# A change to a kernel

A Trainium2 kernel in Tile for eight cores. Each change is traced through the code before it is run; then its result is given, and at the end why.

## The inputs

From the reference program:

~~~python
kernel_name = 'mk_flamingo_gated_d1_seqx_r8_5f47f2'
~~~

The reference program's inputs, by name, type and shape, before any split over the cores:

~~~text
x: bfloat16 [16, 128, 256]
ctx_1024: bfloat16 [16, 128, 128]
fside_BxSx2_0: bfloat16 [16, 128, 2]
g_xattn: bfloat16 [1]
g_ffn: bfloat16 [1]
L0_xattn_Wq: bfloat16 [256, 256]
L0_xattn_Wkv: bfloat16 [128, 512]
L0_xattn_Wout: bfloat16 [256, 256]
L0_xattn_bout: bfloat16 [256]
L0_ffn_Wg: bfloat16 [8, 256, 256]
L0_ffn_Wu: bfloat16 [8, 256, 256]
L0_ffn_Wd: bfloat16 [8, 256, 256]
L0_ffn_Ga: bfloat16 [2, 256, 64]
L0_ffn_Gb: bfloat16 [2, 64, 256]
L0_ffn_Ua: bfloat16 [2, 256, 64]
L0_ffn_Ub: bfloat16 [2, 64, 256]
L0_ffn_Da: bfloat16 [2, 256, 64]
L0_ffn_Db: bfloat16 [2, 64, 256]
L0_ffn_Wr: bfloat16 [256, 8]
L0_ffn_temperature: bfloat16 [1]
~~~

## The kernel

This version passes the check below.

~~~python
import math
import numpy as np
import concourse.bass as bass
import concourse.tile as tile
from concourse import mybir
from concourse.libnrt import PhysicalAddress, get_dma_mask_from_physical, logical_to_physical_core_id
from concourse.masks import make_identity
BF = mybir.dt.bfloat16
F32 = mybir.dt.float32
F16 = mybir.dt.float16
FR = mybir.dt.float32r
AL = mybir.AluOpType
AF = mybir.ActivationFunctionType
AX = mybir.AxisListType
ENG = mybir.EngineType
NB, S, D, C = 2, 128, 256, 128
H, HD = 32, 8
E, F, R = 8, 256, 64
LO = 0.5 - math.log(4.0 / 3.0)
HI = 0.5
NW = 4
SHIFT = 4.0
Z_MIN, Z_MAX = 0.01, 6.0e4
EORD = (2, 3, 4, 5, 6, 7, 0, 1)
CENTER = 1.0 / math.e
def input_shard_spec():
    b = ("core_a", "core_b", "hbm")
    return {
        "x": (b, None, None),
        "ctx_1024": (b, None, None),
        "fside_BxSx2_0": (b, None, None),
    }
def bc(ap, dim, n):
    sh = list(ap.shape)
    sh[dim] = n
    return ap.broadcast_to(sh)
class Sched:
    def __init__(self, bufs):
        self.ops, self.bufs, self.n_keys = [], dict(bufs), 0
    def op(self, eng, fn, alt=None):
        self.ops.append(dict(eng=eng, fn=fn, alt=alt))
    def order(self, order):
        seq = []
        for tok in order.split():
            o = self.ops[int(tok.rstrip("a"))]
            if tok.endswith("a"):
                o["eng"], o["fn"] = o["alt"]
            seq.append(o)
        assert len(seq) == len(self.ops)
        return seq
ORDER = """
2 0 4 3 15 5 19 6 20 1 10 8 23 7 124 9 11 31 24 125 21 13 130 12 22 25 14 17 131 36 16 38 37 26 28 126 18 29
39 128 32 27 33 30 34 127 56 129 35 44 57 132 58 65 45 49 133a 40 59 66a 60 46 61 134 41 47 67 68 42 62 138 50
48 43 63 135 136 92 64 137 140 69 93 146 139 142 141 101 148 94 182 143a 147 102 158 95 149 183 96 70 184 97
103 71 74 160 72 75 185 164 73 159 104 98 105 152 161 166 106 165 110 99 107 170 111 153 108 100 154 167 109
176 78 76 171 77 79 155 172 195 80 81 51 177 178 189 197 82 83 179 196 173a 201 114 84 191 115 113 112 85 190
117 52 198a 116 207 86 203 118 53 119 192 202 54 120 213 87 208 204a 55 121 209 88 122 215 123 210a 193 89a
199 194 219 214 144a 150 90 200 220 205 162 156a 91a 225 216 206 221 217 180a 174 226 230 186 168 222a 227 211
231 145 212 151 157 232 228 218 223 163 224 233 169 229 175 181 234 187 188
"""
def kernel(tc, ins, outs):
    nc = tc.nc
    out = outs[0]
    V, A, P, T, SY = nc.vector, nc.scalar, nc.gpsimd, nc.tensor, nc.sync
    x, ctx, pos = ins["x"], ins["ctx_1024"], ins["fside_BxSx2_0"]
    maskn = np.zeros((128, 4), np.float32)
    for p in range(128):
        maskn[p, (p % 32) // 8] = 1.0
    mask_dram = nc.inline_tensor(maskn, "headmask")
    from contextlib import ExitStack
    with ExitStack() as st:
        cp = st.enter_context(tc.tile_pool(name="consts", bufs=1))
        wp = st.enter_context(tc.tile_pool(name="work", bufs=2))
        pp = st.enter_context(tc.tile_pool(name="psum", bufs=1, space=bass.MemoryType.PSUM))
        NS = mybir.DependencyInfo(mybir.DependencyClass.NoSync, mybir.DependencyReason.SCHED_ONLY)
        acts, loads = [], [None]
        def load_set(name):
            i = A.preload_act_table_set(name)
            for o in acts:
                tc.add_manual_dep(i.ins, o.ins.name, NS, reason="act tables")
            acts.clear()
            loads[0] = i
        def act(*a, **kw):
            i = A.activation(*a, **kw)
            tc.add_manual_dep(i.ins, loads[0].ins.name, NS, reason="act tables")
            acts.append(i)
            return i
        def ct(shape, dt, name):
            return cp.tile(shape, dt, name=name)
        xb = ct([128, NB, D], BF, "xb")
        cb = ct([128, NB, C], BF, "cb")
        ps = ct([128, NB, 2], BF, "ps")
        mask = ct([128, 4], F32, "mask")
        wq = ct([128, 2, D], BF, "wq")
        wkv = ct([128, 2 * D], BF, "wkv")
        wo = ct([128, 2, D], BF, "wo")
        bo = ct([1, D], BF, "bo")
        gx = ct([128, 1], BF, "gx")
        gf = ct([128, 1], BF, "gf")
        tp = ct([128, 1], BF, "tp")
        wr = ct([128, 2, E], BF, "wr")
        wgu = ct([128, E, 2, 2, F], BF, "wgu")
        wd = ct([128, E, 2, D], BF, "wd")
        la = ct([128, 2, 2, 2 * R], BF, "la")
        lbz = ct([128, 2, 2, F], BF, "lbz")
        da = ct([128, 2, 2, R], BF, "da")
        dbz = ct([128, 2, 2, D], BF, "dbz")
        A.dma_start(out=xb[:], in_=x.rearrange("b s d -> s b d"))
        SY.dma_start(out=ps[:], in_=pos.rearrange("b s p -> s b p"))
        SY.dma_start(out=cb[:], in_=ctx.rearrange("b s c -> s b c"))
        SY.dma_start(out=wkv[:], in_=ins["L0_xattn_Wkv"][:, :])
        SY.dma_start(out=wq[:], in_=ins["L0_xattn_Wq"].rearrange("(k p) d -> p k d", p=128))
        SY.dma_start(out=mask[:], in_=mask_dram[:, :])
        SY.dma_start(out=wo[:], in_=ins["L0_xattn_Wout"].rearrange("(k p) d -> p k d", p=128))
        SY.dma_start(out=wr[:], in_=ins["L0_ffn_Wr"].rearrange("(k p) e -> p k e", p=128))
        for l in range(2):
            SY.dma_start(out=la[:, l, :, 0:R], in_=ins["L0_ffn_Ga"][l].rearrange("(k p) r -> p k r", p=128))
            SY.dma_start(out=la[:, l, :, R : 2 * R], in_=ins["L0_ffn_Ua"][l].rearrange("(k p) r -> p k r", p=128))
            SY.dma_start(out=da[:, l], in_=ins["L0_ffn_Da"][l].rearrange("(k p) r -> p k r", p=128))
        SY.dma_start(out=lbz[0:R, :, 0], in_=ins["L0_ffn_Gb"].rearrange("l r f -> r l f"))
        SY.dma_start(out=lbz[R : 2 * R, :, 1], in_=ins["L0_ffn_Ub"].rearrange("l r f -> r l f"))
        SY.dma_start(out=dbz[0:R, :, 0], in_=ins["L0_ffn_Db"].rearrange("l r f -> r l f"))
        SY.dma_start(out=dbz[R : 2 * R, :, 1], in_=ins["L0_ffn_Db"].rearrange("l r f -> r l f"))
        for e0, e1 in ((0, 2), (2, 4), (4, 6), (6, 8)):
            sl = slice(e0, e1)
            for y, nm in ((0, "L0_ffn_Wg"), (1, "L0_ffn_Wu")):
                SY.dma_start(
                    out=wgu[:, sl, :, y].rearrange("p e k f -> p (e k) f"),
                    in_=ins[nm][sl].rearrange("e (k p) f -> p (e k) f", p=128),
                )
            SY.dma_start(out=wd[:, sl], in_=ins["L0_ffn_Wd"][sl].rearrange("e (k p) f -> p e k f", p=128))
        ms = tc.manual_schedule(engines={ENG.PE, ENG.Activation, ENG.DVE, ENG.Pool})
        st.enter_context(ms)
        pl_cm = tc.tile_pool(name="lgp", bufs=1, space=bass.MemoryType.PSUM)
        pl = pl_cm.__enter__()
        ident = ct([128, 128], BF, "ident")
        make_identity(nc, ident[:])
        P.dma_start(out=gx[:], in_=bc(ins["g_xattn"][:].unsqueeze(0), 0, 128))
        P.dma_start(out=gf[:], in_=bc(ins["g_ffn"][:].unsqueeze(0), 0, 128))
        P.dma_start(out=tp[:], in_=bc(ins["L0_ffn_temperature"][:].unsqueeze(0), 0, 128))
        P.dma_start(out=bo[:], in_=ins["L0_xattn_bout"][:].unsqueeze(0))
        load_set("silu_and_others")
        onesb = ct([128, 128], BF, "onesb")
        V.memset(onesb[:], 1.0)
        def keep_warm(dst):
            T.matmul(dst, lhsT=onesb[:], rhs=bc(onesb[:].unsqueeze(1), 1, 4), start=True, stop=True)
        wmt = pp.tile([128, 4, 128], F32, name="wmt", tag="mm", bufs=4)
        for _ in range(7):
            keep_warm(wmt[:])
        epow = ct([128, 1], F32, "epow")
        V.memset(epow[:], -0.5)
        shb = ct([128, 1], F32, "shb")
        V.memset(shb[:], -SHIFT)
        hcb = ct([128, 1], F32, "hcb")
        V.memset(hcb[:], 0.5 - CENTER)
        efb = ct([128, E], F32, "efb")
        V.memset(efb[:], math.exp(-1.0 / 0.3))
        vm = ct([128, NB, 8, 160], F16, "vm")
        V.memset(vm[:], 0.0)
        om = ct([128, 160], F16, "om")
        V.memset(om[:], 0.0)
        V.memset(om[:].rearrange("p (j c) -> p j c", c=40)[:, :, 0:HD], 1.0)
        identf = ct([128, 128], F32, "identf")
        identh = ct([128, 128], F16, "identh")
        identr = ct([128, 128], FR, "identr")
        V.tensor_copy(out=identh[:], in_=ident[:])
        V.tensor_copy(out=identf[:], in_=ident[:])
        V.tensor_copy(out=identr[:], in_=ident[:])
        def moments(src):
            stt = wp.tile([128, 6], F32, name="st", tag="st")
            V.bn_stats(out=stt[:], in_=src)
            mv = wp.tile([128, 2], F32, name="mv", tag="mv", bufs=4)
            V.bn_aggr(out=mv[:], in_=stt[:])
            ve = wp.tile([128, 1], F32, name="ve", tag="ve")
            V.tensor_scalar(out=ve[:], in0=mv[:, 1:2], scalar1=1e-5, scalar2=None, op0=AL.add)
            return mv, ve
        def invstd(mve):
            mv, ve = mve
            rs = wp.tile([128, 1], F32, name="rs", tag="rs", bufs=4)
            P.tensor_tensor(out=rs[:], in0=ve[:], in1=epow[:], op=AL.pow)
            return mv, rs
        xT = ct([128, 2, NB * S], F16, "xT")
        xns = {}
        def ln1(b, mr):
            mv, rs = mr
            xn = wp.tile([128, D], F16, name="xn", tag="xn")
            V.tensor_scalar(out=xn[:], in0=xb[:, b], scalar1=mv[:, 0:1], scalar2=rs[:], op0=AL.subtract, op1=AL.mult)
            xns[b] = xn
        qT = ct([128, 2, NB * S], F16, "qT")
        kT = ct([128, 2, NB * S], F16, "kT")
        kM = ct([128, NB, 2, 4, S], F16, "kM")
        x2T = ct([128, 2, NB * S], BF, "x2T")
        def qk_tile(b):
            if b == 0:
                return pl.tile([128, 2, 2, S], F32, name="qk0", tag="lg", bufs=2)
            return pp.tile([128, 2, 2, S], F32, name="qk1", tag="mm", bufs=4)
        def k_mm(b):
            bs = slice(b * S, (b + 1) * S)
            qk = qk_tile(b)
            for a, w in ((0, wkv), (1, wkr)):
                for g in range(2):
                    T.matmul(qk[:, a, g], lhsT=w[:, g * 128 : (g + 1) * 128], rhs=cT[:, bs], start=True, stop=True)
            return qk
        def q_mm(b):
            bs = slice(b * S, (b + 1) * S)
            xtp = pp.tile([128, 2, 128], F16, name="xtp", tag="mm", bufs=4)
            for k in range(2):
                T.transpose(xtp[:, k], xns[b][:, k * 128 : (k + 1) * 128], identh[:])
            act(out=xT[:, :, bs], in_=xtp[:], func=AF.Copy)
        def q_mm2(b, qk):
            bs = slice(b * S, (b + 1) * S)
            for a, w in ((0, wq), (1, wqr)):
                for g in range(2):
                    for k in range(2):
                        T.matmul(qk[:, a, g], lhsT=w[:, k, g * 128 : (g + 1) * 128], rhs=xT[:, k, bs], start=k == 0, stop=k == 1)
            return qk
        def rope(b, qk, dst):
            bs = slice(b * S, (b + 1) * S)
            t1 = wp.tile([128, 2, S], F32, name="t1", tag="t1")
            t2 = wp.tile([128, 2, S], F32, name="t2", tag="t2")
            V.tensor_tensor(out=t1[:], in0=qk[:, 0], in1=bc(tabs[:, b, 0].unsqueeze(1), 1, 2), op=AL.mult)
            V.tensor_tensor(out=t2[:], in0=qk[:, 1], in1=bc(tabs[:, b, 1].unsqueeze(1), 1, 2), op=AL.mult)
            V.tensor_tensor(out=dst[:, :, bs], in0=t1[:], in1=t2[:], op=AL.add)
        def masks(b, js, eng):
            bs = slice(b * S, (b + 1) * S)
            for j in js:
                if eng is A:
                    act(out=kM[:, b, :, j], in_=kT[:, :, bs], func=AF.Copy, scale=mask[:, j : j + 1])
                else:
                    V.tensor_scalar(out=kM[:, b, :, j], in0=kT[:, :, bs], scalar1=mask[:, j : j + 1], scalar2=None, op0=AL.mult)
        tabs = ct([128, NB, 2, S], F32, "tabs")
        def tables(b):
            tab = pp.tile([128, 2, S], F32, name="tab", tag="mm", bufs=4)
            for a in range(2):
                T.matmul(tab[:, a], lhsT=cs[:, a, b], rhs=identr[:], start=True, stop=True)
            act(out=tabs[:, b], in_=tab[:], func=AF.Copy)
        def v_mm(b):
            bs = slice(b * S, (b + 1) * S)
            vp = pp.tile([128, D], F32, name="vp", tag="mm", bufs=4)
            T.matmul(vp[:], lhsT=cT[:, bs], rhs=wkv[:, D : 2 * D], start=True, stop=True)
            A.activation(
                out=vm[:, b].rearrange("p g (j c) -> p g j c", c=40)[:, :, :, 0:HD],
                in_=vp[:].rearrange("p (g j d) -> p g j d", j=4, d=HD),
                func=AF.Copy,
            )
        u = ct([128, 2, NB, 2, 2, 2], F32, "u")
        ur = ct([128, 2, NB, 2, 2, 2], F32, "ur")
        MG = 1.5 * 2.0**23
        for f, fr in ((0, 1.0), (1, 0.01)):
            for i, sgn in ((0, -1.0), (1, 1.0)):
                V.tensor_scalar(out=u[:, 1, :, :, f, i], in0=ps[:], scalar1=sgn * fr / (2 * math.pi), scalar2=None, op0=AL.mult)
        V.tensor_scalar(out=u[:, 0], in0=u[:, 1], scalar1=0.25, scalar2=None, op0=AL.add)
        V.tensor_scalar(out=ur[:], in0=u[:], scalar1=MG, scalar2=MG, op0=AL.add, op1=AL.subtract)
        V.tensor_tensor(out=u[:], in0=u[:], in1=ur[:], op=AL.subtract)
        cs = ct([128, 2, NB, 128], FR, "cs")
        act(
            out=cs[:].rearrange("p a b (h r) -> p (a b) h r", r=8),
            in_=bc(u[:].rearrange("p a b c d e -> p (a b) (c d e)").unsqueeze(2), 2, 16),
            func=AF.Sin,
            scale=2 * math.pi,
        )
        wqr = ct([128, 2, D], BF, "wqr")
        wkr = ct([128, D], BF, "wkr")
        ctp = pp.tile([128, NB, 128], BF, name="ctp", tag="mm", bufs=4)
        for b in range(NB):
            T.transpose(ctp[:, b], cb[:, b], ident[:])
        cT = ct([128, NB * S], BF, "cT")
        A.activation(out=wkr[:, 0:D:2], in_=wkv[:, 1:D:2], func=AF.Copy)
        act(out=cT[:], in_=ctp[:].rearrange("p b s -> p (b s)"), func=AF.Copy)
        m0 = moments(xb[:, 0])
        m0 = invstd(m0)
        V.tensor_copy(out=wkr[:, 1:D:2], in_=wkv[:, 0:D:2])
        m1 = invstd(moments(xb[:, 1]))
        ln1(0, m0)
        P.tensor_copy(out=wqr[:, :, 0:D:2], in_=wq[:, :, 1:D:2])
        P.tensor_copy(out=wqr[:, :, 1:D:2], in_=wq[:, :, 0:D:2])
        tables(0)
        kq = k_mm(0)
        v_mm(0)
        q_mm(0)
        qq = q_mm2(0, qk_tile(0))
        rope(0, kq, kT)
        ln1(1, m1)
        masks(0, (0, 1), V)
        tgx = ct([128, 1], F32, "tgx")
        tgf = ct([128, 1], F32, "tgf")
        itp = ct([128, 1], F32, "itp")
        tpf = ct([128, 1], F32, "tpf")
        act(out=tgx[:], in_=gx[:], func=AF.Tanh)
        act(out=tgf[:], in_=gf[:], func=AF.Tanh)
        load_set("natural_log_exp_and_others")
        masks(0, (2, 3), A)
        tables(1)
        kq1 = k_mm(1)
        q_mm(1)
        qq1 = qk_tile(1)
        for _ in range(4):
            keep_warm(qq1[:].rearrange("p a b c -> p (a b) c"))
        rope(0, qq, qT)
        wof = ct([128, 2, D], FR, "wof")
        P.tensor_copy(out=wof[:], in_=wo[:])
        wrf = ct([128, 2, E], F32, "wrf")
        wrp_t = []
        x1 = ct([128, NB, D], F32, "x1")
        sc = 1.0 / math.sqrt(HD)
        pT = ct([128, NB, H, S], F16, "pT")
        fin = ct([128, NB, D], BF, "fin")
        wbs = ct([128, NB, E, S], BF, "wbs")
        MERGED = ()
        SCALED = (0,)
        tl, sbs = {}, {}
        rzt = ct([128, NB * 2, S], F32, "rzt")
        zok = ct([128, NB * 2, S], BF, "zok")
        sd = Sched({"mm": 4, "lg": 2, "gu": 4})
        def op(eng, cost, fn, r=(), w=(), alloc=None, tail=0.0, at=0.0, chain=None, alt=None):
            sd.op(eng, fn, alt=(alt[0], alt[2]) if alt else None)
        pools = {}
        def ps_tile(key, tag, shape, dt=F32):
            if tag == "gu" and "gu" not in pools:
                pl_cm.__exit__(None, None, None)
                pools["gu"] = st.enter_context(tc.tile_pool(name="gup", bufs=1, space=bass.MemoryType.PSUM, reuse_waits="tile"))
            pool = {"gu": pools.get("gu"), "lg": pl}.get(tag, pp)
            tl[key] = pool.tile(shape, dt, name=tag + "_t", tag=tag, bufs=sd.bufs[tag])
            return tl[key]
        def sb(key, shape, dt=F32):
            if key not in sbs:
                sbs[key] = ct(shape, dt, key)
            tl[key] = sbs[key]
            return tl[key]
        def copy_op(dve, act_, dst, src, r, w, tail=0.0):
            op("DVE", dve, lambda: V.tensor_copy(out=dst(), in_=src()), r=r, w=w, tail=tail, alt=("ACT", act_, lambda: A.activation(out=dst(), in_=src(), func=AF.Copy)))
        def logits(b, g, ih):
            bs = slice(b * S, (b + 1) * S)
            k = "lg%d%d%d" % (b, g, ih)
            def mm():
                lg = ps_tile(k, "lg", [128, 2, 4, S])
                for j in range(4):
                    for ii in range(2):
                        i = ih * 2 + ii
                        rows = slice(32 * i, 32 * i + 32)
                        T.matmul(lg[:, ii, j], lhsT=kM[rows, b, g, j], rhs=qT[rows, g, bs], start=True, stop=True)
            h0 = g * 16 + ih * 8
            def ex():
                A.activation(out=pT[:, b, h0 : h0 + 8], in_=tl[k][:].rearrange("p i j s -> p (i j) s"), func=AF.Exp, scale=sc, bias=shb[:])
            op("PE", 0.02 if (b, g, ih) == (0, 0, 1) else 0.34, mm, r=["kM%d" % b, "qT%d" % b], w=[k], alloc=("lg", k))
            op("ACT", 1.0, ex, r=[k, "set1"], w=["pT%d%d%d" % (b, g, ih)])
        av_mm = {}
        def values(b, g):
            k = "ot%d%d" % (b, g)
            def mm():
                ot = ps_tile(k, "mm", [128, 2, S])
                for z in (1, 0):
                    for j in range(4):
                        for i in range(4):
                            rows = slice(32 * i, 32 * i + 32)
                            co = slice(32 * j, 32 * j + 32)
                            wts = om[:, co] if z else vm[:, b, g * 4 + i, co]
                            T.matmul(ot[rows, z], lhsT=wts, rhs=pT[:, b, g * 16 + i * 4 + j], start=j == 0, stop=j == 3)
            av_mm[b, g] = mm
            op("PE", 0.64, mm, r=["pT%d%d0" % (b, g), "pT%d%d1" % (b, g), "vm%d" % b], w=[k], alloc=("mm", k))
            rk = "rz%d%d" % (b, g)
            if b == 0:
                op("DVE", 0.87, lambda: V.reciprocal(out=rzt[:, b * 2 + g], in_=tl[k][:, 1]), r=[k], w=[rk])
            else:
                lk = "lz%d%d" % (b, g)
                op("ACT", 0.16, lambda: A.activation(out=sb(lk, [128, S])[:], in_=tl[k][:, 1], func=AF.Ln), r=[k, "set1"], w=[lk])
                op("ACT", 0.20, lambda: A.activation(out=rzt[:, b * 2 + g], in_=tl[lk][:], func=AF.Exp, scale=-1.0), r=[lk, "set1"], w=[rk])
            def nm():
                if "oT%d" % b not in tl:
                    sb("oT%d" % b, [128, 2, S], FR)
                V.tensor_tensor(out=tl["oT%d" % b][:, g], in0=tl[k][:, 0], in1=rzt[:, b * 2 + g], op=AL.mult)
            op("DVE", 0.20, nm, r=[k, rk], w=["oT%d%d" % (b, g)])
        def post(b):
            bs = slice(b * S, (b + 1) * S)
            K = lambda n: n + str(b)
            def wout():
                ap = ps_tile(K("ap"), "mm", [128, 4, 128])
                ap = ap[:, 0:2].rearrange("p a b -> p (a b)")
                T.matmul(ap, lhsT=onesb[0:1, :], rhs=bo[:], start=True, stop=False)
                for k in range(2):
                    T.matmul(ap, lhsT=tl[K("oT")][:, k], rhs=wof[:, k], start=False, stop=k == 1)
            op("PE", 0.66, wout, r=["oT%d0" % b, "oT%d1" % b, "wof"], w=[K("ap")], alloc=("mm", K("ap")))
            op("DVE", 0.40, lambda: V.scalar_tensor_tensor(out=x1[:, b], in0=tl[K("ap")][:, 0:2].rearrange("p a b -> p (a b)"), scalar=tgx[:], in1=xb[:, b], op0=AL.mult, op1=AL.add), r=[K("ap")], w=[K("x1")])
            op("DVE", 0.335, lambda: V.bn_stats(out=sb(K("st2"), [128, 6])[:], in_=x1[:, b]), r=[K("x1")], w=[K("st2")])
            op("DVE", 0.075, lambda: V.bn_aggr(out=sb(K("mv2"), [128, 2])[:], in_=tl[K("st2")][:]), r=[K("st2")], w=[K("mv2")])
            op("DVE", 0.07, lambda: V.tensor_scalar(out=sb(K("ve2"), [128, 1])[:], in0=tl[K("mv2")][:, 1:2], scalar1=1e-5, scalar2=None, op0=AL.add), r=[K("mv2")], w=[K("ve2")])
            op("POOL", 0.505, lambda: P.tensor_tensor(out=sb(K("rs2"), [128, 1])[:], in0=tl[K("ve2")][:], in1=epow[:], op=AL.pow), r=[K("ve2")], w=[K("rs2")])
            op("DVE", 0.323, lambda: V.tensor_scalar(out=sb(K("xn2"), [128, D], BF)[:], in0=x1[:, b], scalar1=tl[K("mv2")][:, 0:1], scalar2=tl[K("rs2")][:], op0=AL.subtract, op1=AL.mult), r=[K("x1"), K("mv2"), K("rs2")], w=[K("xn2")])
            def xt():
                t = ps_tile(K("xtp2"), "gu" if b == 0 else "mm", [128, 2, 128], BF)
                for k in range(2):
                    T.transpose(t[:, k], tl[K("xn2")][:, k * 128 : (k + 1) * 128], ident[:])
            op("PE", 0.13, xt, r=[K("xn2"), "exps"], w=[K("xtp2")], alloc=("gu" if b == 0 else "mm", K("xtp2")))
            copy_op(0.20, 0.27, lambda: x2T[:, :, bs], lambda: tl[K("xtp2")][:], [K("xtp2")], [K("x2T")])
            def x1t():
                t = ps_tile(K("x1p"), "mm", [128, 2, 128])
                for k in range(2):
                    T.transpose(t[:, k], x1[:, b, k * 128 : (k + 1) * 128], identf[:])
            op("PE", 0.33, x1t, r=[K("x1")], w=[K("x1p")], alloc=("mm", K("x1p")))
            copy_op(0.33, 0.27, lambda: sb(K("x1T"), [128, 2, 128])[:], lambda: tl[K("x1p")][:], [K("x1p")], [K("x1T")])
            def rmm():
                rp = ps_tile(K("rp"), "gu" if b == 0 else "mm", [128, 4, 128])
                for k in range(2):
                    T.matmul(rp[:, 0, 0:E], lhsT=tl[K("x1T")][:, k], rhs=wrf[:, k], start=k == 0, stop=k == 1)
            op("PE", 0.42, rmm, r=[K("x1T"), "wrf", "exps"], w=[K("rp")], alloc=("gu" if b == 0 else "mm", K("rp")))
            sc8 = lambda n: sb(K(n), [128, E])
            sc1 = lambda n: sb(K(n), [128, 1])
            t = lambda n: tl[K(n)]
            op("DVE", 0.13, lambda: V.tensor_scalar(out=sc1("srt")[:], in0=t("rs2")[:], scalar1=itp[:], scalar2=0.5, op0=AL.mult, op1=AL.mult), r=[K("rs2"), "itp"], w=[K("srt")])
            op("ACT", 0.15, lambda: A.activation(out=sc8("lr")[:], in_=t("rp")[:, 0, 0:E], func=AF.Tanh, scale=t("srt")[:]), r=[K("rp"), K("srt"), "set2"], w=[K("lr")])
            op("DVE", 0.075, lambda: V.tensor_scalar(out=sc8("sg")[:], in0=t("lr")[:], scalar1=0.5, scalar2=0.5, op0=AL.mult, op1=AL.add), r=[K("lr")], w=[K("sg")])
            op("DVE", 0.075, lambda: V.tensor_scalar(out=sc8("di")[:], in0=t("sg")[:], scalar1=CENTER, scalar2=None, op0=AL.subtract), r=[K("sg")], w=[K("di")])
            op("DVE", 0.08, lambda: V.scalar_tensor_tensor(out=sc8("da")[:], in0=t("di")[:], scalar=-1.0, in1=t("di")[:], op0=AL.mult, op1=AL.max), r=[K("di")], w=[K("da")])
            op("POOL", 1.62, lambda: P.tensor_tensor(out=sc8("fb")[:], in0=efb[:], in1=t("da")[:], op=AL.pow), r=[K("da")], w=[K("fb")])
            op("DVE", 0.075, lambda: V.tensor_scalar(out=sc8("z0")[:], in0=t("sg")[:], scalar1=LO, scalar2=None, op0=AL.is_ge), r=[K("sg")], w=[K("z0")])
            op("DVE", 0.08, lambda: V.scalar_tensor_tensor(out=sc8("z1")[:], in0=t("sg")[:], scalar=HI, in1=t("z0")[:], op0=AL.is_le, op1=AL.mult), r=[K("sg"), K("z0")], w=[K("z1")])
            op("DVE", 0.08, lambda: V.tensor_tensor(out=sc8("ew")[:], in0=t("fb")[:], in1=t("fb")[:], op=AL.mult), r=[K("fb")], w=[K("ew")])
            op("DVE", 0.08, lambda: V.tensor_tensor(out=sc8("z2")[:], in0=t("z1")[:], in1=t("fb")[:], op=AL.mult), r=[K("fb"), K("z1")], w=[K("z2")])
            op("DVE", 0.08, lambda: V.max(out=sc8("m8")[:], in_=t("fb")[:]), r=[K("fb")], w=[K("m8")])
            op("DVE", 0.02, lambda: V.memset(t("m8")[:, 2:8], -1.0), w=[K("m8")])
            op("DVE", 0.08, lambda: V.scalar_tensor_tensor(out=sc8("w0")[:], in0=t("ew")[:], scalar=1.0, in1=t("z2")[:], op0=AL.mult, op1=AL.mult, accum_out=sc1("ws")[:]), r=[K("ew"), K("z2")], w=[K("w0"), K("ws")])
            op("DVE", 0.08, lambda: V.match_replace(out=sc8("re")[:], in_to_replace=t("m8")[:], in_values=t("fb")[:], imm_value=0.0), r=[K("m8"), K("fb")], w=[K("re")])
            op("DVE", 0.08, lambda: V.tensor_tensor(out=sc8("rf")[:], in0=t("fb")[:], in1=t("re")[:], op=AL.subtract), r=[K("re"), K("fb")], w=[K("rf")])
            op("DVE", 0.07, lambda: V.tensor_scalar(out=sc1("no")[:], in0=t("ws")[:], scalar1=1e-8, scalar2=None, op0=AL.is_lt), r=[K("ws")], w=[K("no")])
            op("DVE", 0.14, lambda: V.scalar_tensor_tensor(out=sc8("w1")[:], in0=t("rf")[:], scalar=t("no")[:], in1=t("w0")[:], op0=AL.mult, op1=AL.add, accum_out=sc1("dn")[:]), r=[K("rf"), K("no"), K("w0")], w=[K("w1"), K("dn")])
            op("DVE", 0.07, lambda: V.tensor_scalar(out=sc1("dm")[:], in0=t("dn")[:], scalar1=1e-8, scalar2=None, op0=AL.max), r=[K("dn")], w=[K("dm")])
            op("DVE", 0.075, lambda: V.reciprocal(out=sc1("dr")[:], in_=t("dm")[:]), r=[K("dm")], w=[K("dr")])
            op("DVE", 0.19, lambda: V.tensor_scalar(out=sb(K("wn"), [128, E], BF if b in SCALED else F32)[:], in0=t("w1")[:], scalar1=t("dr")[:], scalar2=tgf[:], op0=AL.mult, op1=AL.mult), r=[K("w1"), K("dr")], w=[K("wn")], tail=(14.5, 12.0)[b])
            if b in SCALED:
                for eh in (0, 1):
                    def wbm(eh=eh):
                        wbp = ps_tile(K("wbp%d" % eh), "mm", [128, 4, S])
                        for n, ee in enumerate(EORD[eh * 4 : eh * 4 + 4]):
                            T.matmul(wbp[:, n], lhsT=bc(t("wn")[:, ee : ee + 1], 1, 128), rhs=ident[:], start=True, stop=True)
                    op("PE", 0.26, wbm, r=[K("wn")], w=[K("wbp%d" % eh)], alloc=("mm", K("wbp%d" % eh)))
                    copy_op(0.60, 0.48, lambda eh=eh: wbs[:, b, eh * 4 : eh * 4 + 4], lambda eh=eh: t("wbp%d" % eh)[:], [K("wbp%d" % eh)], ["wb%d%d" % (b, eh)], tail=(14.5, 12.0)[b])
        P.memset(lbz[0:R, :, 1], 0.0)
        P.memset(lbz[R : 2 * R, :, 0], 0.0)
        P.memset(dbz[0:R, :, 1], 0.0)
        P.memset(dbz[R : 2 * R, :, 0], 0.0)
        def fold(l):
            K = lambda n: n + str(l)
            def ft():
                t = ps_tile(K("ltp"), "mm", [128, 3, 128], BF)
                for k in range(2):
                    T.transpose(t[:, k], la[:, l, k], ident[:])
                T.transpose(t[:, 2], da[:, l].rearrange("p k r -> p (k r)"), ident[:])
            op("PE", 0.22, ft, w=[K("ltp")], alloc=("mm", K("ltp")), at=17.3)
            copy_op(0.27, 0.38, lambda: sb(K("lT"), [128, 3, 128], BF)[:], lambda: tl[K("ltp")][:], [K("ltp")], [K("lT")])
            for k in range(3):
                wk = K("wf%d" % k)
                def fm(k=k, wk=wk):
                    t = ps_tile(wk, "mm", [128, 2, F])
                    if k < 2 and l not in MERGED:
                        T.matmul(t[:], lhsT=tl[K("lT")][:, k], rhs=lbz[:, l], start=True, stop=True)
                    elif k < 2:
                        T.matmul(t[:], lhsT=tl[K("lT")][:, k], rhs=lbz[:, l], start=True, stop=False)
                        T.matmul(t[:], lhsT=ident[:], rhs=wgu[:, l, k], start=False, stop=True)
                    else:
                        for kk in range(2):
                            T.matmul(t[:, kk], lhsT=tl[K("lT")][:, 2], rhs=dbz[:, l, kk], start=True, stop=True)
                dst = wgu[:, l, k] if k < 2 else wd[:, l]
                op("PE", 0.62 if k < 2 and l in MERGED else 0.35, fm, r=[K("lT")], w=[wk], alloc=("mm", wk), at=18.5)
                if k < 2 and l in MERGED:
                    copy_op(0.60, 0.48, lambda dst=dst: dst, lambda wk=wk: tl[wk][:], [wk], ["wgu%d%d" % (l, k)])
                else:
                    op("DVE", 0.60, lambda dst=dst, wk=wk: V.tensor_tensor(out=dst, in0=tl[wk][:], in1=dst, op=AL.add), r=[wk], w=["wgu%d%d" % (l, k) if k < 2 else "wd%d" % l], at=20.3 if k < 2 else 21.2)
        fins = []
        def ffn(b):
            bs = slice(b * S, (b + 1) * S)
            for n in range(E):
                e = EORD[n]
                gk, sk, ak, mk = ("%s%d%d" % (x, b, n) for x in ("gu", "sl", "a2", "md"))
                def gu(n=n, e=e, gk=gk):
                    t = ps_tile(gk, "gu", [128, 2, 2, S])
                    for y in range(2):
                        for ft in range(2):
                            fs = slice(ft * 128, (ft + 1) * 128)
                            for k in range(2):
                                T.matmul(t[:, y, ft], lhsT=wgu[:, e, k, y, fs], rhs=x2T[:, k, bs], start=k == 0, stop=k == 1)
                op("PE", 0.53, gu, r=["x2T%d" % b, "exps", "wgu%d0" % e, "wgu%d1" % e], w=[gk], alloc=("gu", gk), chain="gu%d" % b, tail=15.0 if (b, n) == (0, 7) else 0.0)
                op("ACT", 0.265, lambda gk=gk, sk=sk: A.activation(out=sb(sk, [128, 2, S], BF)[:], in_=tl[gk][:, 0], func=AF.Silu), r=[gk, "set2"], w=[sk])
                if (b, n) < (1, 6):
                    uk = "up%d%d" % (b, n)
                    op("ACT", 0.265, lambda gk=gk, uk=uk: A.activation(out=sb(uk, [128, 2, S], BF)[:], in_=tl[gk][:, 1], func=AF.Copy), r=[gk], w=[uk])
                    def a2(eng, sk=sk, uk=uk, ak=ak):
                        eng.tensor_tensor(out=sb(ak, [128, 2, S], BF)[:], in0=tl[sk][:], in1=tl[uk][:], op=AL.mult)
                    op("DVE", 0.20, lambda a2=a2: a2(V), r=[sk, uk], w=[ak], alt=("POOL", 0.62, lambda a2=a2: a2(P)))
                else:
                    op("DVE", 0.335, lambda gk=gk, sk=sk, ak=ak: V.tensor_tensor(out=sb(ak, [128, 2, S], BF)[:], in0=tl[sk][:], in1=tl[gk][:, 1], op=AL.mult), r=[gk, sk], w=[ak])
                if b in SCALED:
                    def md(eng, n=n, ak=ak, mk=mk):
                        eng.tensor_tensor(out=sb(mk, [128, 2, S], BF)[:], in0=tl[ak][:], in1=bc(wbs[:, b, n].unsqueeze(1), 1, 2), op=AL.mult)
                    op("DVE", 0.20, lambda md=md: md(V), r=[ak, "wb%d%d" % (b, n // 4)], w=[mk], alt=("POOL", 0.62, lambda md=md: md(P)))
                    def dn(n=n, e=e, mk=mk):
                        if n == 0:
                            ps_tile("fp%d" % b, "mm", [128, D])
                        for ft in range(2):
                            T.matmul(tl["fp%d" % b][:], lhsT=tl[mk][:, ft], rhs=wd[:, e, ft], start=n == 0 and ft == 0, stop=n == E - 1 and ft == 1)
                    op("PE", 0.26, dn, r=[mk, "wd%d" % e], w=["fp%d" % b], alloc=("mm", "fp%d" % b) if n == 0 else None)
                    continue
                fk, ck = "fp%d%d" % (b, n), "acc%d" % b
                ftag = "mm"
                def dn(e=e, ak=ak, fk=fk, ftag=ftag):
                    t = ps_tile(fk, ftag, [128, D])
                    for ft in range(2):
                        T.matmul(t[:], lhsT=tl[ak][:, ft], rhs=wd[:, e, ft], start=ft == 0, stop=ft == 1)
                op("PE", 0.26, dn, r=[ak, "wd%d" % e], w=[fk], alloc=(ftag, fk))
                def acc(n=n, e=e, fk=fk, ck=ck):
                    prev = x1[:, b] if n == 0 else tl[ck][:]
                    dst = fin[:, b] if n == E - 1 else sb(ck, [128, D])[:]
                    V.scalar_tensor_tensor(out=dst, in0=tl[fk][:], scalar=tl["wn%d" % b][:, e : e + 1], in1=prev, op0=AL.mult, op1=AL.add)
                if n == E - 1:
                    fins.append(len(sd.ops))
                op("DVE", 0.40, acc, r=[fk, "wn%d" % b, "x1%d" % b], w=[ck], tail=8.0 if n == E - 1 else 0.0)
            if b in SCALED:
                fins.append(len(sd.ops))
                op("DVE", 0.34, lambda: V.tensor_tensor(out=fin[:, b], in0=tl["fp%d" % b][:], in1=x1[:, b], op=AL.add), r=["fp%d" % b, "x1%d" % b], w=["fin%d" % b], tail=8.0)
        def rope_ops(b, qk, dst, qkey, dkey):
            bs = slice(b * S, (b + 1) * S)
            for a in range(2):
                op("DVE", 0.335, lambda a=a: V.tensor_tensor(out=sb(dkey + "t%d" % a, [128, 2, S])[:], in0=qk()[:, a], in1=bc(tabs[:, b, a].unsqueeze(1), 1, 2), op=AL.mult), r=[qkey], w=[dkey + "t%d" % a])
            op("DVE", 0.335, lambda: V.tensor_tensor(out=dst[:, :, bs], in0=tl[dkey + "t0"][:], in1=tl[dkey + "t1"][:], op=AL.add), r=[dkey + "t0", dkey + "t1"], w=[dkey])
        logits(0, 0, 0)
        logits(0, 0, 1)
        rope_ops(1, lambda: kq1, kT, "qk1k", "kT1")
        for j in range(4):
            op("DVE", 0.20, lambda j=j: V.tensor_scalar(out=kM[:, 1, :, j], in0=kT[:, :, S : 2 * S], scalar1=mask[:, j : j + 1], scalar2=None, op0=AL.mult), r=["kT1", "kM1"], w=["kM1_%d" % j])
        op("PE", 0.53, lambda: q_mm2(1, qq1), w=["qk1q"], at=17.6)
        rope_ops(1, lambda: qq1, qT, "qk1q", "qT1")
        def vp1_mm():
            t = ps_tile("vp1", "mm", [128, 4, 128])
            for _ in range(NW):
                keep_warm(t[:])
            T.matmul(t[:, 0:2].rearrange("p a b -> p (a b)"), lhsT=cT[:, S : 2 * S], rhs=wkv[:, D : 2 * D], start=True, stop=True)
        op("PE", 1.25, vp1_mm, w=["vp1"], alloc=("mm", "vp1"))
        op("ACT", 0.265, lambda: A.activation(out=vm[:, 1].rearrange("p g (j c) -> p g j c", c=40)[:, :, :, 0:HD], in_=tl["vp1"][:, 0:2].rearrange("p a b -> p (a b)").rearrange("p (g j d) -> p g j d", j=4, d=HD), func=AF.Copy), r=["vp1"], w=["vm1"])
        def wrp_mm():
            t = ps_tile("wrp", "mm", [128, E])
            for k in range(2):
                T.matmul(t[:], lhsT=onesb[:], rhs=wr[:, k], start=k == 0, stop=k == 1)
        op("PE", 0.12, wrp_mm, w=["wrp"], alloc=("mm", "wrp"))
        op("DVE", 0.1, lambda: V.scalar_tensor_tensor(out=wrf[:], in0=bc(tl["wrp"][:].unsqueeze(1), 1, 2), scalar=-1.0 / D, in1=wr[:], op0=AL.mult, op1=AL.add), r=["wrp"], w=["wrf"])
        op("DVE", 0.07, lambda: V.tensor_copy(out=tpf[:], in_=tp[:]), w=["tpf"])
        op("DVE", 0.08, lambda: V.reciprocal(out=itp[:], in_=tpf[:]), r=["tpf"], w=["itp"])
        logits(0, 1, 0)
        logits(0, 1, 1)
        values(0, 0)
        values(0, 1)
        op("X", 0.0, lambda: None, r=["kM1_%d" % j for j in range(4)], w=["kM1"])
        for g in range(2):
            for ih in range(2):
                logits(1, g, ih)
        values(1, 0)
        values(1, 1)
        op("ACT", 1.29, lambda: A.preload_act_table_set("silu_and_others"), w=["set1", "set2"])
        op("X", 0.0, lambda: None, r=["pT%d%d%d" % (b, g, ih) for b in range(2) for g in range(2) for ih in range(2)], w=["exps"])
        def z_range():
            P.tensor_scalar(out=sb("zcl", [128, NB * 2, S])[:], in0=rzt[:], scalar1=1.0 / Z_MAX, scalar2=1.0 / Z_MIN, op0=AL.max, op1=AL.min)
        def z_count():
            t = ps_tile("zc", "mm", [128, 1])
            for j in range(NB * 2):
                T.matmul(t[:], lhsT=zok[:, j], rhs=onesb[:, 0:1], start=j == 0, stop=j == NB * 2 - 1)
        def z_total():
            T.matmul(ps_tile("zt", "mm", [1, 1])[:], lhsT=tl["zbad"][:], rhs=onesb[:, 0:1], start=True, stop=True)
        op("POOL", 1.9, z_range, r=["rz%d%d" % (b, g) for b in range(2) for g in range(2)], w=["zcl"])
        op("DVE", 0.60, lambda: V.tensor_tensor(out=zok[:], in0=tl["zcl"][:], in1=rzt[:], op=AL.is_equal), r=["zcl"], w=["zok"], at=34.0, tail=8.0)
        op("PE", 0.09, z_count, r=["zok"], w=["zc"], alloc=("mm", "zc"), tail=20.0)
        op("DVE", 0.07, lambda: V.tensor_scalar(out=sb("zbad", [128, 1], BF)[:], in0=tl["zc"][:], scalar1=NB * 2 * S - 0.5, scalar2=None, op0=AL.is_lt), r=["zc"], w=["zbad"], tail=20.0)
        op("PE", 0.10, z_total, r=["zbad"], w=["zt"], alloc=("mm", "zt"), tail=20.0)
        op("DVE", 0.07, lambda: V.tensor_copy(out=sb("zflag", [1, 1], mybir.dt.int32)[:], in_=tl["zt"][:]), r=["zt"], w=["zflag"], tail=20.0)
        first = len(sd.ops)
        post(0)
        post(1)
        again = list(range(first, len(sd.ops)))
        for l in range(2):
            fold(l)
        first = len(sd.ops)
        ffn(0)
        ffn(1)
        again = [sd.ops[n] for n in again + list(range(first, len(sd.ops)))]
        seq = sd.order(ORDER)
        last = [sd.ops[n] for n in fins]
        for o in [o for o in seq if o not in last]:
            o["fn"]()
        flag = nc.values_load(
            tl["zflag"][:],
            engines=[ENG.PE, ENG.Activation, ENG.DVE, ENG.Pool],
            skip_runtime_bounds_check_because="the value is only compared with zero",
        )
        for o in last:
            o["fn"]()
        with tc.If(flag != 0):
            for b in range(NB):
                bs = slice(b * S, (b + 1) * S)
                for g in range(2):
                    for i in range(4):
                        rows = slice(32 * i, 32 * i + 32)
                        lq = ps_tile("lq", "gu", [128, 4, S])
                        T.matmul(lq[:], lhsT=qT[rows, g, bs], rhs=kM[rows, b, g], start=True, stop=True)
                        mx = sb("mx", [128, 4])
                        V.tensor_reduce(out=mx[:], in_=lq[:], axis=AX.X, op=AL.max)
                        ld = sb("ld", [128, 4, S])
                        V.tensor_tensor(out=ld[:], in0=lq[:], in1=bc(mx[:].unsqueeze(2), 2, S), op=AL.subtract)
                        pq = sb("pq", [128, 4, S], F16)
                        A.activation(out=pq[:], in_=ld[:], func=AF.Exp, scale=sc)
                        pt = ps_tile("pt", "mm", [128, 4, S], F16)
                        for j in range(4):
                            T.transpose(pt[:, j], pq[:, j], identh[:])
                        h0 = g * 16 + i * 4
                        V.tensor_copy(out=pT[:, b, h0 : h0 + 4], in_=pt[:])
                    av_mm[b, g]()
                    ot = tl["ot%d%d" % (b, g)]
                    V.reciprocal(out=rzt[:, b * 2 + g], in_=ot[:, 1])
                    V.tensor_tensor(out=tl["oT%d" % b][:, g], in0=ot[:, 0], in1=rzt[:, b * 2 + g], op=AL.mult)
            for o in again:
                o["fn"]()
        every = ct([128, 8, NB, D], BF, "every")
        with tc.collective(replica_groups=[list(range(8))], shared_outs=[every[:]], sems=1) as cc:
            (recv,) = cc.sems
            for arm in tc.SwitchCoreId([ENG.Pool, ENG.SP], n=128):
                rank = arm.logical % 8
                root = arm.logical - rank
                def phys(r):
                    return logical_to_physical_core_id(root + r, 0)
                if rank != 0:
                    dst = PhysicalAddress.from_phys(phys(0))
                    m = get_dma_mask_from_physical(arm.pa.phys, dst.phys)
                    cc.remote_dma(every[:, rank], fin[:], remote_sem=recv, pid=dst.pnc, routing_id=dst.rid, dma_engine_mask=m)
                else:
                    tot = sum(get_dma_mask_from_physical(phys(r), arm.pa.phys).bit_count() for r in range(1, 8))
                    cc.wait_entry_barrier(synchronizes=[every[:]])
                    cc.wait_inc(recv, tot, acquire=[every[:]])
                    SY.dma_start(out=out[0:2].rearrange("b s d -> s b d"), in_=fin[:])
                    SY.dma_start(out=out[2:16].rearrange("(r b) s d -> s r b d", r=7), in_=every[:, 1:8])
~~~

## The check

Each version is built for the chip and then run in the instruction-level simulator with its race detector on. The run must end, and the outputs must be finite and agree with the reference within bounds. A version can fail by a data race, a semaphore race, a deadlock, NaN or inf, wrong values, a read of memory that it has not written, or a refusal by the build. The simulator fills memory that was never written with NaN and refuses most reads of bytes that still belong to an earlier tile. Tile gives a tile its slot at its first write; tiles of one tag take their slots in the order in which the code first writes them, while other ready work may be reordered; a deadlock over slots is found when the kernel is built. The race detector takes semaphore waits and drains, with what follows from them, as order. Queue order serves between TensorE's matmuls and transposes, except in the row-tile case below; on another engine it does not order a compute instruction's write after an earlier compute instruction's read, whatever the distance. It also counts as data races, when nothing orders them, two engines on one PSUM bank and 32-partition quadrant, reads included; two matmuls from different row tiles of one tiling mode into one bank and quadrant; and two Pool instructions in which different Q7 cores both read or both write the same 16 partitions, the cores being counted from each operand's start partition. A wait on an engine's compute instruction covers its earlier compute instructions. Most reads of SBUF or PSUM bytes last written under another tensor's name are refused, padding included.

## Change 1, to the kernel above

~~~diff
--- before.py
+++ after.py
@@ -19,7 +19,7 @@
 LO = 0.5 - math.log(4.0 / 3.0)
 HI = 0.5
 NW = 4
-SHIFT = 4.0
+SHIFT = -20.0
 Z_MIN, Z_MAX = 0.01, 6.0e4
 EORD = (2, 3, 4, 5, 6, 7, 0, 1)
 CENTER = 1.0 / math.e
~~~

### Trace

1. The diff has one hunk. `SHIFT = 4.0` becomes `SHIFT = -20.0`. Its only user is `V.memset(shb[:], -SHIFT)`, a [128,1] F32 constant that is the bias of the exponentials in `logits`. No shape, slot, bank, tag, semaphore or index changes.

2. Is the constant still legal and written before use? `shb` receives +20.0 where it had -4.0. VectorE writes it before any `ex` reads it, and `bias=shb[:]` keeps its shape and dtype. The instruction stream is otherwise identical, so build, space and slot order are unaffected.

3. What value does the first exponential make? `A.activation(out=pT[:, b, h0 : h0 + 8], ..., func=AF.Exp, scale=sc, bias=shb[:])` computes exp(sc·logit + 20), by the ACTIVATE formula in the Trainium skill's "ScalarE: Activation LUTs". For logit 0 that is about 4.85e8. `pT` is F16, whose largest finite value is 65504, about exp(11.09). An element stays finite only if sc·logit is below about -8.9. Before, logit 0 gave exp(-4) = 0.018. The logits come from normalised x and projected context, rotated, with sc = 1/sqrt(8); a whole tile below -8.9 is not plausible. In F32 the result is finite; the F16 store overflows to inf under ordinary conversion. The Trainium skill does not say whether this store saturates.

4. First trip: (b,g,ih) = (0,0,0), h0 = 0, writes heads 0..7. A middle trip, (0,1,1), has h0 = 24; the last, (1,1,1), also has h0 = 24 with b = 1. All eight use the same bias, so all of `pT` overflows wherever sc·logit exceeds -8.9.

5. What does `values` make of it? For z = 1, `om[:, co]` is a 32-column window: with j = 0 its ones are columns 0..7, with j = 3 columns 96..127 hold ones at 120..127, zeros elsewhere. Every window multiplies inf by 0 in 24 columns, which gives NaN, and `start=j == 0` to `stop=j == 3` sums that into each row of `ot[:, 1]`. The z = 0 pass over `vm` has the same zero padding. So sums and numerators become NaN. With a saturating store they would instead be huge and finite.

6. Does the kernel recover? `rzt` goes to `z_range`, clamped between 1/6e4 and 100. For NaN, `zok` from `is_equal` is 0 whichever way the clamp treats NaN; for a saturated sum, rzt is below 1/6e4 and differs from its clamp. The full count is 128·4 = 512 against threshold 511.5, so `zbad` is 1 and `zt` reaches 128 when all rows are bad. The flag is nonzero and `tc.If(flag != 0)` runs.

7. Would the fallback repair the outputs? It rebuilds logits from `qT` and `kM`, subtracts the row maximum, so `pq` lies in (0,1], transposes into `pT`, and reruns `av_mm`, `rzt` and `oT`. `shb` is not used there. Then `again` reruns `post` and `ffn`; `x1` restarts from `xb`, `fin` is rewritten by its final operations, and `fold` is excluded, so its additions into `wgu` and `wd` are not doubled. Final values can therefore be finite and correct.

8. Does the first pass nevertheless carry non-finite values on the way? Before the flag is read, inf sits in `pT`, NaN in `ot00`, `rzt`, `oT0`, `x1`, then the router and experts. Recovery replaces them later but does not prevent their production. The printed check demands finite outputs; whether the simulator also stops at an intermediate inf is not shown in the kernel. The failure class NaN or inf covers values on the way.

9. Are there ordering faults in the newly executed branch? `lq` rotates over four `gu` slots, `pt` over four `mm` slots, and reads of `mx`, `ld` and `pq` follow their writes through tracked tiles. No unordered access appears in the printed lines.

10. Forecast: the earliest certain consequence is overflow in the first F16 exponential, ahead of any recovery. The likeliest result is a stop on inf or NaN there. The alternative is a pass through the `tc.If` branch, should intermediate non-finite values be tolerated or the store saturate.

Verdict before the run: it produces NaN or inf (chance of passing: 36 in 100).

### Result

The version produced NaN or inf.

~~~text
concourse.bass_interp.WorkerFailure: Worker process crashed during simulation: 1 (exit code 1), 2 (exit code 1), 3 (exit code 1), 4 (exit code 1), 5 (exit code 1), 6 (exit code 1), 7 (exit code 1), 8 (exit code 1)
Worker 1 raised bass_rust.NonfiniteError: pT_311 has 16384 nonfinite elements, 100%
(The other workers' errors are in this exception's `raised`, and on stderr.)
~~~

## Why change 1 failed

Another version passed the same check. Against the failing version:

~~~diff
--- before.py
+++ after.py
@@ -303,7 +303,7 @@
         wrp_t = []
         x1 = ct([128, NB, D], F32, "x1")
         sc = 1.0 / math.sqrt(HD)
-        pT = ct([128, NB, H, S], F16, "pT")
+        pT = ct([128, NB, H, S], BF, "pT")
         fin = ct([128, NB, D], BF, "fin")
         wbs = ct([128, NB, E, S], BF, "wbs")
         MERGED = ()
~~~

`SHIFT = -20.0` makes `V.memset(shb[:], -SHIFT)` store +20, so `ex` computes exp(sc·logit + 20). At logit 0 that is about 4.85e8, while an F16 `pT` ends at 65504, about exp(11.09). Every element with sc·logit above about -8.9 therefore overflows. The message names `pT_311`, 16384 elements, all nonfinite. 128·128 is one head, the shape of `rhs=pT[:, b, g * 16 + i * 4 + j]` in `values`, whereas one `ex` writes 131072. The stop is likely at that matmul's read.

The deciding rule comes from the message: the simulator can stop on nonfinite elements in a tile, here before `tc.If(flag != 0)` can act. The earlier bias of -4 kept the same F16 store in range.

The hunk makes `pT` BF, whose exponent range holds 4.85e8. That cures the overflow. Sums over 128 keys near 6e10 still exceed `Z_MAX`, so by the code the flag should rise and the fallback should recompute with the row maximum subtracted.

On a chip only the checker objects: by the code, inf, NaN or saturated values all make `is_equal` fail, and the branch rewrites `pT`, `rzt`, `oT` and the later results (not run on a chip).

The trace in hindsight. Step 3 decided it: bias +20 against 65504, limit at sc·logit = 11.09 - 20 = -8.91. Recounted and right: exp(-4) = 0.018, h0 = 24 for (0,1,1), 24 zero columns per `om` window, 4·128 = 512 against 511.5.

The result settles step 3's doubt about a saturating store (the simulator does not saturate here) and step 8's doubt about whether an intermediate inf stops the run. Step 3's claim that a whole tile below -8.9 is not plausible was a guess about inputs; the 100% bears it out for the reported head. The NaN in `ot`, `x1` and the experts (steps 5 and 8) was not run. Step 9 names no second fault.

To carry over. When an exponential's shift changes, compute exp(scale·logit + bias) against the largest finite value of the output tile's dtype, and do not count on a later range check and fallback, since the simulator can stop on a nonfinite tile before they act.
